# A change to a kernel

A Trainium2 kernel in raw Bass. Each change is traced through the code before it is run; then its result is given, and at the end why.

## The inputs

From the reference program:

~~~python
kernel_name = 'mk_dlrm_tower_d1_rec_r8_6d1f04'
~~~

The reference program's inputs, by name, type and shape:

~~~text
r_dense_features: float32 [2048, 128]
ids: int32 [2048, 26]
tbl_0: float32 [1250, 128]
tbl_1: float32 [125000, 128]
tbl_2: float32 [1000, 128]
tbl_3: float32 [1250, 128]
tbl_4: float32 [12500, 128]
tbl_5: float32 [1000, 128]
tbl_6: float32 [1000, 128]
tbl_7: float32 [12500, 128]
tbl_8: float32 [12500, 128]
tbl_9: float32 [1250, 128]
tbl_10: float32 [1000, 128]
tbl_11: float32 [1250, 128]
tbl_12: float32 [12500, 128]
tbl_13: float32 [1000, 128]
tbl_14: float32 [1000, 128]
tbl_15: float32 [12500, 128]
tbl_16: float32 [1250, 128]
tbl_17: float32 [12500, 128]
tbl_18: float32 [1250, 128]
tbl_19: float32 [12500, 128]
tbl_20: float32 [1000, 128]
tbl_21: float32 [1250, 128]
tbl_22: float32 [1000, 128]
tbl_23: float32 [1000, 128]
tbl_24: float32 [1000, 128]
tbl_25: float32 [1250, 128]
W_top1: float32 [607, 512]
b_top1: float32 [512]
W_top2: float32 [512, 256]
b_top2: float32 [256]
W_top3: float32 [256, 1]
~~~

## The kernel

This version passes the check below.

~~~python
from contextlib import ExitStack
import concourse.bass as bass
from concourse import mybir
ALU = mybir.AluOpType
ACT = mybir.ActivationFunctionType
F32 = mybir.dt.float32
BF16 = mybir.dt.bfloat16
F32R = mybir.dt.float32r
I32 = mybir.dt.int32
U32 = mybir.dt.uint32
P = 128
BATCH = 2048
DIM = 128
TABLES = 26
FEATS = TABLES + 1
FEATS_PAD = 32
LEFT = FEATS - 1
PAIRS = FEATS * (FEATS - 1) // 2
H1, H2 = 512, 256
TILES = BATCH // P
DUOS = TILES // 2
COLS = 2 * P
LANES = 4
QT = P // LANES
QD = 2 * QT
QB = 4
DOT_BANKS = QT // QB
PICK_SETS = [(5, 6), (13, 14), (23, 24)]
PICKED = [f for s in PICK_SETS for f in s]
SETS = len(PICK_SETS)
PICKS = len(PICKED)
PICK_ROWS = 1000
PICK_CHUNKS = 8
PICK_K = PICK_ROWS // PICK_CHUNKS
PARTS = 2
HIGH_BITS = -(1 << 12)
GATHERED = [f for f in range(TABLES) if f not in PICKED]
SLOTS = [0] + [f + 1 for f in GATHERED]
ROW_BUFS = 4
TB = 4
FEAT_BATCHES = -(-len(SLOTS) // TB)
TURN_BATCHES = -(-(LEFT // 2) // TB)
PCHUNKS = 3
PK = PAIRS // PCHUNKS
L1_STEP = TURN_BATCHES + PCHUNKS
L2_STEP = L1_STEP + H1 // P
L3_STEP = L2_STEP + H2 // P
TAIL_STEPS = L3_STEP + 1
PICK_PIECES = 4
BUILD_PIECES = 4
assert PK * PCHUNKS == PAIRS and PICK_K * PICK_CHUNKS == PICK_ROWS
assert FEAT_BATCHES % 2 == 0 and TAIL_STEPS % 2 == 0 and LEFT % 2 == 0
def runs(features):
    found = []
    for at, f in enumerate(features):
        if found and f == found[-1][1] + found[-1][2]:
            found[-1][2] += 1
        else:
            found.append([at, f, 1])
    return found
def pair_base(b):
    return b * (FEATS - 1) - b * (b - 1) // 2
def build(nc, dense, ids, tables, W1, b1, W2, b2, W3, out):
    with ExitStack() as ctx:
        def sb(name, shape, dt=F32):
            return ctx.enter_context(nc.sbuf_tensor(name, shape, dt))
        def ps(name, shape):
            return ctx.enter_context(nc.psum_tensor(name, shape, F32))
        def sem(name):
            return ctx.enter_context(nc.semaphore(name))
        idx = sb("idx", [P, ROW_BUFS, TABLES], I32)
        rows = sb("rows", [P, ROW_BUFS, len(SLOTS), DIM])
        feats = sb("feats", [P, 2, P, FEATS_PAD])
        dots = sb("dots", [P, LEFT, QD])
        pairs = sb("pairs", [QD, LANES, PAIRS])
        pairs_t = sb("pairs_t", [PK, PCHUNKS, COLS])
        dense_t = sb("dense_t", [P, 2, LANES, 2, QT])
        h1 = sb("h1", [P, H1 // P, COLS])
        h2 = sb("h2", [P, H2 // P, COLS])
        narrow = sb("narrow", [P, BATCH])
        y = narrow[FEATS_PAD:FEATS_PAD + 1, :]
        ids_t = narrow[0:2 * PICKS, 0:BATCH // 2].bitcast(BF16)
        spread = narrow[0:2 * PICKS, BATCH // 2:BATCH // 2 + PICKS * P // 2].bitcast(BF16).rearrange("k (t p) -> k t p", t=PICKS)
        ident = sb("ident", [P, P])
        w1_dense = sb("w1_dense", [P, H1])
        w1_dense2 = h1[:, 0:2, :].rearrange("p c s -> p (c s)")
        w1_pairs = sb("w1_pairs", [PK, PCHUNKS, H1])
        w2 = sb("w2", [P, H1 // P, H2])
        w3 = sb("w3", [P, H2 // P])
        bias1 = sb("bias1", [P, H1 // P])
        bias2 = sb("bias2", [P, H2 // P])
        parts = sb("parts", [PICK_K, PICKS, PARTS, PICK_CHUNKS, DIM], F32R)
        onehot = sb("onehot", [PICK_K, 2, PICK_CHUNKS, 2 * COLS], F32R)
        stage = [feats[0:PICK_K, 0, n * QT:(n + 1) * QT, :].rearrange("k (c s) f -> k c (s f)", c=PICK_CHUNKS) for n in range(2)]
        high = [feats[0:PICK_K, 1, n * QT:(n + 1) * QT, :].rearrange("k (c s) f -> k c (s f)", c=PICK_CHUNKS) for n in range(2)]
        spare = dots[:, :, :].rearrange("p b q -> p (b q)")
        ids_all = spare[:, 0:TILES * TABLES].bitcast(I32).rearrange("p (t f) -> p t f", t=TILES)
        spare = spare[:, TILES * TABLES:]
        ids_hl = spare[:, 0:TILES * 2 * PICKS].rearrange("p (t f) -> p t f", t=TILES)
        ids_hi = spare[:, TILES * 2 * PICKS:TILES * 3 * PICKS].bitcast(BF16)[:, 0:TILES * PICKS].rearrange("p (t f) -> p t f", t=TILES)
        row_int = sb("row_int", [P, PICK_CHUNKS], I32)
        row_of = sb("row_of", [P, PICK_CHUNKS])
        feat_ps = [ps(f"feat_ps{k}", [P, TB, P]) for k in range(2)]
        dot_ps = [ps(f"dot_ps{k}", [P, QB, P]) for k in range(2)]
        tail_ps = [ps(f"tail_ps{k}", [P, TB, P]) for k in range(2)]
        ids_ps = ps("ids_ps", [P, 2 * COLS])
        pick_ps = ps("pick_ps", [P, 2, COLS])
        idx_in = [sem(f"idx_in{i}") for i in range(ROW_BUFS)]
        dense_in = [sem(f"dense_in{i}") for i in range(ROW_BUFS)]
        rows_in = [sem(f"rows_in{i}") for i in range(ROW_BUFS)]
        sp_passed = sem("sp_passed")
        pool_passed = sem("pool_passed")
        pe_passed = sem("pe_passed")
        w1_in = sem("w1_in")
        w1p_in = sem("w1p_in")
        w2_in = sem("w2_in")
        small_in = sem("small_in")
        ids_in = sem("ids_in")
        table_in = [sem(f"table_in{k}") for k in range(2)]
        ident_zero = sem("ident_zero")
        ident_ready = sem("ident_ready")
        spread_zero = sem("spread_zero")
        spread_half = sem("spread_half")
        spread_ready = sem("spread_ready")
        row_int_ready = sem("row_int_ready")
        row_of_ready = sem("row_of_ready")
        feats_zero = sem("feats_zero")
        w1_summed = sem("w1_summed")
        ids_hi_ready = sem("ids_hi_ready")
        ids_hl_ready = sem("ids_hl_ready")
        ids_turned = sem("ids_turned")
        ids_t_ready = sem("ids_t_ready")
        high_ready = sem("high_ready")
        high_cut = sem("high_cut")
        low_cut = sem("low_cut")
        feat_done = sem("feat_done")
        dot_done = sem("dot_done")
        tail_done = sem("tail_done")
        spread_done = sem("spread_done")
        pick_done = sem("pick_done")
        feat_out = [sem("feat_out_dve"), sem("feat_out_act")]
        dot_out = sem("dot_out")
        tail_out = [sem("tail_out_act"), sem("tail_out_dve")]
        onehot_ready = sem("onehot_ready")
        pick_out = sem("pick_out")
        y_out = sem("y_out")
        y_v = y.rearrange("o (u i q j) -> o u j i q", u=DUOS, i=2, j=LANES)
        ids_v = ids.rearrange("(g i p) f -> p g i f", p=P, i=ROW_BUFS)
        dense_v = dense.rearrange("(g i p) d -> p g i d", p=P, i=ROW_BUFS)
        block = ctx.enter_context(nc.Block())
        @block.sync
        def _(sp):
            def load_tile(g, i):
                sp.dma_start(idx[:, i, :], ids_v[:, g, i, :] if isinstance(g, int) else
                             ids_v[:, bass.ds(g, 1), i, :].rearrange("p g f -> p (g f)")).then_inc(idx_in[i], 16)
                sp.dma_start(rows[:, i, 0, :], dense_v[:, g, i, :] if isinstance(g, int) else
                             dense_v[:, bass.ds(g, 1), i, :].rearrange("p g d -> p (g d)")).then_inc(dense_in[i], 16)
            def load_table(n):
                if n >= 2:
                    sp.wait_ge(low_cut, n - 1)
                sp.dma_start(stage[n % 2], tables[PICKED[n]].rearrange("(k c) d -> k c d", c=PICK_CHUNKS)
                             ).then_inc(table_in[n % 2], 16)
            load_tile(0, 0)
            sp.dma_start(ids_all, ids.rearrange("(t p) f -> p t f", p=P)).then_inc(ids_in, 16)
            load_table(0)
            load_table(1)
            for i in range(1, ROW_BUFS):
                load_tile(0, i)
            for n in range(2, PICKS):
                load_table(n)
            sp.dma_start(w1_pairs[:, :, :], W1[DIM:DIM + PAIRS, :].rearrange("(c k) n -> k c n", c=PCHUNKS)).then_inc(w1p_in, 16)
            sp.dma_start(w2[:, :, :], W2.rearrange("(c k) n -> k c n", k=P)).then_inc(w2_in, 16)
            with sp.Fori(1, TILES // ROW_BUFS) as g:
                for i in range(ROW_BUFS):
                    sp.wait_ge(feat_done, g * (ROW_BUFS * FEAT_BATCHES) + (i + 1 - ROW_BUFS) * FEAT_BATCHES)
                    sp.sem_inc(sp_passed, 1)
                    load_tile(g, i)
            sp.wait_ge(tail_out[1], DUOS * (TAIL_STEPS // 2) + 1)
            sp.dma_start(out.rearrange("(o s) one -> o (s one)", o=1), y).then_inc(y_out, 16)
            sp.wait_ge(y_out, 16)
        @block.gpsimd
        def _(pool):
            def gather_tile(i):
                for slot, f in enumerate(GATHERED):
                    pool.indirect_dma_start(
                        out=rows[:, i, 1 + slot, :], out_offset=None, in_=tables[f][:, :],
                        in_offset=bass.IndirectOffsetOnAxis(ap=idx[:, i, f:f + 1].bitcast(U32), axis=0),
                    ).then_inc(rows_in[i], 16)
            nc.gpsimd.memset(ident[:, :], 0.0).then_inc(ident_zero, 1)
            nc.gpsimd.memset(spread, 0.0).then_inc(spread_zero, 1)
            nc.gpsimd.iota(row_int[:, :], pattern=[[1, PICK_CHUNKS]], base=0, channel_multiplier=PICK_CHUNKS
                           ).then_inc(row_int_ready, 1)
            pool.wait_ge(ident_zero, 1)
            nc.gpsimd.affine_select(out=ident[:, :], in_=ident[:, :], compare_op=ALU.not_equal, fill=1.0,
                                    base=0, pattern=[[-1, P]], channel_multiplier=1).then_inc(ident_ready, 1)
            for part, before, after in ((0, spread_zero, spread_half), (1, spread_half, spread_ready)):
                pool.wait_ge(before, 1)
                nc.gpsimd.affine_select(out=spread, in_=spread, compare_op=ALU.not_equal, fill=1.0,
                                        base=-part * PICKS, pattern=[[-1, PICKS], [0, P]], channel_multiplier=1
                                        ).then_inc(after, 1)
            for i in range(ROW_BUFS):
                pool.wait_ge(idx_in[i], 16)
                gather_tile(i)
            with pool.Fori(1, TILES // ROW_BUFS) as g:
                for i in range(ROW_BUFS):
                    pool.wait_ge(idx_in[i], (g + 1) * 16)
                    pool.wait_ge(feat_done, g * (ROW_BUFS * FEAT_BATCHES) + (i + 1 - ROW_BUFS) * FEAT_BATCHES)
                    pool.sem_inc(pool_passed, 1)
                    gather_tile(i)
        @block.tensor
        def _(pe):
            def feat_batch(g, buf, b):
                if b == 0:
                    pe.wait_ge(dense_in[buf], (g + 1) * 16)
                    pe.wait_ge(rows_in[buf], (g + 1) * (16 * len(GATHERED)))
                n = buf * FEAT_BATCHES + b
                pe.wait_ge(feat_out[b % 2], g * (ROW_BUFS * FEAT_BATCHES // 2) + n // 2 + 1)
                for s in range(b * TB, min(b * TB + TB, len(SLOTS))):
                    mm = pe.transpose(feat_ps[b % 2][:, s % TB, :], rows[:, buf, s, :], ident[:, :])
                mm.then_inc(feat_done, 1)
            def dot_tile(g, duo, i, next_tile):
                buf = 2 * duo + i
                pe.wait_ge(feat_out[0], g * (ROW_BUFS * FEAT_BATCHES // 2) + (buf + 1) * (FEAT_BATCHES // 2) + 1)
                pe.wait_ge(feat_out[1], g * (ROW_BUFS * FEAT_BATCHES // 2) + (buf + 1) * (FEAT_BATCHES // 2) + 1)
                pe.wait_ge(pick_out, g * (2 * SETS) + (duo + 1) * SETS + 1)
                for k in range(DOT_BANKS):
                    pe.wait_ge(dot_out, g * (ROW_BUFS * DOT_BANKS) + buf * DOT_BANKS + k + 1)
                    for n in range(QB):
                        x = feats[:, i, (k * QB + n) * LANES:(k * QB + n + 1) * LANES, :]
                        mm = pe.matmul(dot_ps[k % 2][:, n, 0:LANES * LEFT], x.rearrange("d s f -> d (s f)"),
                                       x[:, :, 0:LEFT], start=True, stop=True)
                    mm.then_inc(dot_done, 1)
                    if next_tile and k < FEAT_BATCHES:
                        feat_batch(*next_tile, k)
            def spread_ids(u, before, k):
                pe.wait_ge(onehot_ready, before + k + 1)
                pe.sem_inc(pe_passed, 1)
                for t in range(2):
                    cols = slice(u * COLS, (u + 1) * COLS) if isinstance(u, int) else bass.ds(u * COLS, COLS)
                    mm = pe.matmul(ids_ps[:, t * COLS:(t + 1) * COLS], spread[:, 2 * k + t, :], ids_t[:, cols],
                                   start=True, stop=True)
                mm.then_inc(spread_done, 1)
            def pick(duo, before, k, pieces=range(PICK_PIECES)):
                for piece in pieces:
                    if piece == 0:
                        pe.wait_ge(onehot_ready, before + k + 2)
                        pe.wait_ge(pick_out, before + k + 1)
                    t, half = piece // 2, piece % 2
                    for c in range(half * PICK_CHUNKS // 2, (half + 1) * PICK_CHUNKS // 2):
                        for part in range(PARTS):
                            mm = pe.matmul(pick_ps[:, t, :], parts[:, 2 * k + t, part, c, :],
                                           onehot[:, (duo * SETS + k) % 2, c, t * COLS:(t + 1) * COLS],
                                           start=(c == 0 and part == 0), stop=(c == PICK_CHUNKS - 1 and part == PARTS - 1))
                    if piece == PICK_PIECES - 1:
                        mm.then_inc(pick_done, 1)
            def tail_free(g, duo, step):
                pe.wait_ge(tail_out[step % 2], g * TAIL_STEPS + duo * (TAIL_STEPS // 2) + step // 2 + 1)
            def tail_whole(g, duo, steps):
                pe.wait_ge(tail_out[0], g * TAIL_STEPS + duo * (TAIL_STEPS // 2) + (steps + 1) // 2 + 1)
                pe.wait_ge(tail_out[1], g * TAIL_STEPS + duo * (TAIL_STEPS // 2) + steps // 2 + 1)
            def turn(g, duo, m):
                if m == 0:
                    pe.wait_ge(dot_out, g * (ROW_BUFS * DOT_BANKS) + 2 * (duo + 1) * DOT_BANKS + 2)
                tail_free(g, duo, m)
                for h in range(m * TB, min(m * TB + TB, LEFT // 2)):
                    mm = pe.transpose(tail_ps[m % 2][:, h % TB, :], dots[:, 2 * h:2 * h + 2, :], ident[:, :])
                mm.then_inc(tail_done, 1)
            def turn_back(g, duo, c):
                if c == 0:
                    tail_whole(g, duo, TURN_BATCHES)
                m = TURN_BATCHES + c
                tail_free(g, duo, m)
                pe.sem_inc(pe_passed, 1)
                to = tail_ps[m % 2][0:PK, :, :].rearrange("p t s -> p (t s)")
                for j in range(LANES):
                    mm = pe.transpose(to[:, j * QD:(j + 1) * QD], pairs[:, j, c * PK:(c + 1) * PK], ident[0:QD, 0:QD])
                mm.then_inc(tail_done, 1)
            def layer1(g, duo):
                tail_whole(g, duo, L1_STEP)
                for n in range(H1 // P):
                    m = L1_STEP + n
                    tail_free(g, duo, m)
                    to, cols = tail_ps[m % 2][:, 0:2, :], slice(n * P, (n + 1) * P)
                    pe.matmul(to, w1_dense[:, cols], dense_t[:, duo, :, :, :].rearrange("d j i q -> d (j i q)"), start=True, stop=False)
                    for c in range(PCHUNKS):
                        mm = pe.matmul(to, w1_pairs[:, c, cols], pairs_t[:, c, :], start=False, stop=(c == PCHUNKS - 1))
                    mm.then_inc(tail_done, 1)
            def layer2(g, duo):
                tail_whole(g, duo, L2_STEP)
                for n in range(H2 // P):
                    m = L2_STEP + n
                    for c in range(H1 // P):
                        mm = pe.matmul(tail_ps[m % 2][:, 0:2, :], w2[:, c, n * P:(n + 1) * P], h1[:, c, :],
                                       start=(c == 0), stop=(c == H1 // P - 1))
                    mm.then_inc(tail_done, 1)
            def layer3(g, duo):
                tail_whole(g, duo, L3_STEP)
                for c in range(H2 // P):
                    mm = pe.matmul(tail_ps[L3_STEP % 2][0:1, 0:2, :], w3[:, c:c + 1], h2[:, c, :],
                                   start=(c == 0), stop=(c == H2 // P - 1))
                mm.then_inc(tail_done, 1)
            def step(g, duo, ahead):
                u, other, before = g * 2 + duo + 1, 1 - duo, g * (2 * SETS) + (duo + 1) * SETS
                def picks(k, *pieces):
                    if ahead:
                        pick(other, before, k, pieces)
                if ahead:
                    spread_ids(u, before, 0)
                dot_tile(g, duo, 0, (g, 2 * duo + 1))
                if ahead:
                    spread_ids(u, before, 1)
                dot_tile(g, duo, 1, (g + duo, 2 * other) if ahead else None)
                if ahead:
                    spread_ids(u, before, 2)
                picks(0, 0, 1)
                turn(g, duo, 0)
                turn(g, duo, 1)
                picks(0, 2)
                turn(g, duo, 2)
                turn(g, duo, 3)
                picks(0, 3)
                turn_back(g, duo, 0)
                turn_back(g, duo, 1)
                picks(1, 0)
                turn_back(g, duo, 2)
                picks(1, 1, 2)
                layer1(g, duo)
                picks(1, 3)
                layer2(g, duo)
                picks(2, 0, 1, 2, 3)
                layer3(g, duo)
            pe.sem_inc(pick_done, 2)
            pe.wait_ge(ident_ready, 1)
            pe.wait_ge(ids_hl_ready, 2)
            for m in range(TILES // TB):
                if m >= 2:
                    pe.wait_ge(ids_t_ready, m - 1)
                for t in range(TB):
                    mm = pe.transpose(tail_ps[m % 2][0:2 * PICKS, t, :], ids_hl[:, m * TB + t, :], ident[:, :])
                mm.then_inc(ids_turned, 1)
            pe.wait_ge(ids_t_ready, TILES // TB)
            pe.wait_ge(spread_ready, 1)
            spread_ids(0, 0, 0)
            for k in range(SETS):
                if k + 1 < SETS:
                    spread_ids(0, 0, k + 1)
                pe.wait_ge(high_cut, 2 * (k + 1))
                pe.wait_ge(low_cut, 2 * (k + 1))
                pick(0, 0, k)
            pe.wait_ge(feats_zero, 1)
            pe.wait_ge(w1_summed, 1)
            pe.wait_ge(w1p_in, 16)
            pe.wait_ge(w2_in, 16)
            pe.wait_ge(small_in, 48)
            for b in range(FEAT_BATCHES):
                feat_batch(0, 0, b)
            with pe.Fori(0, DUOS // 2 - 1) as g:
                step(g, 0, True)
                step(g, 1, True)
            step(DUOS // 2 - 1, 0, True)
            step(DUOS // 2 - 1, 1, False)
        def feat_views(i, b):
            features = SLOTS[b * TB:b * TB + TB]
            for at, f, n in runs(features):
                yield feats[:, i, :, f:f + n].rearrange("d s f -> d f s"), feat_ps[b % 2][:, at:at + n, :]
        def dot_views(i, k, j):
            at, low = i * QT + k * QB, FEATS_PAD * j
            return (dots[low:low + FEATS_PAD, :, at:at + QB],
                    dot_ps[k % 2][low:low + FEATS_PAD, :, j * LEFT:(j + 1) * LEFT].rearrange("a n b -> a b n"))
        def turn_views(m):
            for b in range(2 * m * TB, min(2 * m * TB + 2 * TB, LEFT)):
                low = QD * (b % 2)
                src = tail_ps[m % 2][low:low + QD, (b // 2) % TB, :].rearrange("p (j a) -> p j a", j=LANES)
                yield pairs[:, :, pair_base(b):pair_base(b) + LEFT - b], src[:, :, b + 1:FEATS]
        def turn_back_views(m):
            return pairs_t[:, m - TURN_BATCHES, :], tail_ps[m % 2][0:PK, 0:2, :].rearrange("p t s -> p (t s)")
        def layer_views(m):
            src = tail_ps[m % 2][:, 0:2, :].rearrange("p t s -> p (t s)")
            if m < L2_STEP:
                n = m - L1_STEP
                return h1[:, n, :], src, bias1[:, n:n + 1]
            n = m - L2_STEP
            return h2[:, n, :], src, bias2[:, n:n + 1]
        @block.vector
        def _(dve):
            def features(g, buf, b):
                dve.wait_ge(feat_done, g * (ROW_BUFS * FEAT_BATCHES) + buf * FEAT_BATCHES + b + 1)
                i = buf % 2
                if b == 0:
                    nc.vector.tensor_copy(dense_t[:, buf // 2, :, i, :], feat_ps[0][:, 0, :].rearrange("d (q j) -> d j q", j=LANES))
                for to, src in feat_views(i, b):
                    last = nc.vector.tensor_copy(to, src)
                last.then_inc(feat_out[0], 1)
            def build_onehot(duo, before, k, chunks=range(PICK_CHUNKS)):
                for c in chunks:
                    if c == 0:
                        dve.wait_ge(spread_done, before + k + 1)
                        dve.wait_ge(pick_done, before + k + 1)
                    last = nc.vector.tensor_scalar(onehot[:, (duo * SETS + k) % 2, c, :], ids_ps[0:PICK_K, :],
                                                   row_of[0:PICK_K, c:c + 1], None, ALU.is_equal)
                    if c == PICK_CHUNKS - 1:
                        last.then_inc(onehot_ready, 1)
            def tail(g, duo, m):
                dve.wait_ge(tail_done, g * (2 * TAIL_STEPS) + duo * TAIL_STEPS + m + 1)
                if m < TURN_BATCHES:
                    for to, src in turn_views(m):
                        last = nc.vector.tensor_copy(to, src)
                elif m < L1_STEP:
                    last = nc.vector.tensor_copy(*turn_back_views(m))
                elif m < L3_STEP:
                    to, src, bias = layer_views(m)
                    last = nc.vector.tensor_scalar(to, src, bias, 0.0, ALU.add, ALU.max)
                else:
                    u = g * 2 + duo
                    to = y_v[:, u, :, :, :] if isinstance(u, int) else \
                        y_v[:, bass.ds(u, 1), :, :, :].rearrange("o u j i q -> o (u j) i q")
                    src = tail_ps[m % 2][0:1, 0:2, :].rearrange("o t s -> o (t s)")
                    last = nc.vector.tensor_copy(to, src.rearrange("o (j i q) -> o j i q", j=LANES, i=2))
                last.then_inc(tail_out[1], 1)
            def step(g, duo, ahead):
                other, before = 1 - duo, g * (2 * SETS) + (duo + 1) * SETS
                for i, follows in ((0, (g, 2 * duo + 1)), (1, (g + duo, 2 * other) if ahead else None)):
                    for b in range(0, FEAT_BATCHES, 2):
                        if follows:
                            features(*follows, b)
                        if ahead:
                            build_onehot(other, before, i, range(b * PICK_CHUNKS // FEAT_BATCHES, (b + 2) * PICK_CHUNKS // FEAT_BATCHES))
                for m in range(1, TAIL_STEPS, 2):
                    tail(g, duo, m)
                    piece = (m - TURN_BATCHES + 1) // 2
                    if ahead and 0 <= piece < BUILD_PIECES:
                        build_onehot(other, before, 2, range(piece * PICK_CHUNKS // BUILD_PIECES, (piece + 1) * PICK_CHUNKS // BUILD_PIECES))
            for s in (feat_out[0], tail_out[1], onehot_ready):
                dve.sem_inc(s, 1)
            dve.wait_ge(row_int_ready, 1)
            nc.vector.tensor_copy(row_of[:, :], row_int[:, :]).then_inc(row_of_ready, 1)
            dve.wait_ge(ids_in, 16)
            for k, (f, _) in enumerate(PICK_SETS):
                last = nc.vector.tensor_copy(ids_hi[:, :, 2 * k:2 * k + 2], ids_all[:, :, f:f + 2])
            last.then_inc(ids_hi_ready, 1)
            dve.wait_ge(ids_hi_ready, 1)
            nc.vector.tensor_copy(ids_hl[:, :, 0:PICKS], ids_hi[:, :, :]).then_inc(ids_hl_ready, 1)
            for k, (f, _) in enumerate(PICK_SETS):
                last = nc.vector.tensor_tensor(ids_hl[:, :, PICKS + 2 * k:PICKS + 2 * k + 2], ids_all[:, :, f:f + 2],
                                               ids_hi[:, :, 2 * k:2 * k + 2], ALU.subtract)
            last.then_inc(ids_hl_ready, 1)
            for m in range(TILES // TB):
                dve.wait_ge(ids_turned, m + 1)
                nc.vector.tensor_copy(ids_t[:, m * TB * P:(m + 1) * TB * P],
                                      tail_ps[m % 2][0:2 * PICKS, :, :].rearrange("p t s -> p (t s)")).then_inc(ids_t_ready, 1)
            dve.wait_ge(row_of_ready, 1)
            for k in range(SETS):
                build_onehot(0, 0, k)
                for n in (2 * k, 2 * k + 1):
                    dve.wait_ge(table_in[n % 2], 16 * (k + 1))
                    if k:
                        dve.wait_ge(high_cut, n - 1)
                        dve.wait_ge(low_cut, n - 1)
                    nc.vector.tensor_scalar(high[n % 2].bitcast(I32), stage[n % 2].bitcast(I32), HIGH_BITS, None,
                                            ALU.bitwise_and).then_inc(high_ready, 1)
                for n in (2 * k, 2 * k + 1):
                    dve.wait_ge(high_ready, n + 1)
                    nc.vector.tensor_tensor(parts[:, n, 1, :, :], stage[n % 2], high[n % 2], ALU.subtract).then_inc(low_cut, 1)
            dve.wait_ge(low_cut, PICKS)
            dve.wait_ge(high_cut, PICKS)
            nc.vector.memset(feats[:, :, :, FEATS:FEATS_PAD], 0.0).then_inc(feats_zero, 1)
            dve.wait_ge(w1_in, 32)
            nc.vector.tensor_tensor(w1_dense[:, :], w1_dense[:, :], w1_dense2, ALU.add).then_inc(w1_summed, 1)
            for b in range(0, FEAT_BATCHES, 2):
                features(0, 0, b)
            with dve.Fori(0, DUOS // 2 - 1) as g:
                step(g, 0, True)
                step(g, 1, True)
            step(DUOS // 2 - 1, 0, True)
            step(DUOS // 2 - 1, 1, False)
        @block.scalar
        def _(act):
            def features(g, buf, b):
                act.wait_ge(feat_done, g * (ROW_BUFS * FEAT_BATCHES) + buf * FEAT_BATCHES + b + 1)
                for to, src in feat_views(buf % 2, b):
                    last = nc.scalar.copy(to, src)
                last.then_inc(feat_out[1], 1)
            def tile_dots(g, duo, i, next_tile):
                for k in range(DOT_BANKS):
                    act.wait_ge(dot_done, g * (ROW_BUFS * DOT_BANKS) + (2 * duo + i) * DOT_BANKS + k + 1)
                    for j in range(LANES):
                        last = nc.scalar.copy(*dot_views(i, k, j))
                    last.then_inc(dot_out, 1)
                    if next_tile and k < FEAT_BATCHES and k % 2 == 1:
                        features(*next_tile, k)
            def picked(before, k):
                act.wait_ge(pick_done, before + k + 3)
                f = 1 + PICK_SETS[k][0]
                nc.scalar.copy(feats[:, :, :, f:f + 2].rearrange("d i s f -> d f i s"),
                               pick_ps[:, :, :].rearrange("d f (i s) -> d f i s", i=2)).then_inc(pick_out, 1)
            def tail(g, duo, *steps):
                for m in steps:
                    act.wait_ge(tail_done, g * (2 * TAIL_STEPS) + duo * TAIL_STEPS + m + 1)
                    if m < TURN_BATCHES:
                        for to, src in turn_views(m):
                            last = nc.scalar.copy(to, src)
                    elif m < L1_STEP:
                        last = nc.scalar.copy(*turn_back_views(m))
                    else:
                        to, src, bias = layer_views(m)
                        last = nc.scalar.activation(to, src, ACT.Relu, bias=bias)
                    last.then_inc(tail_out[0], 1)
            def step(g, duo, ahead):
                before = g * (2 * SETS) + (duo + 1) * SETS
                tile_dots(g, duo, 0, (g, 2 * duo + 1))
                tile_dots(g, duo, 1, (g + duo, 2 - 2 * duo) if ahead else None)
                tail(g, duo, 0, 2)
                if ahead:
                    picked(before, 0)
                tail(g, duo, 4, 6, 8, 10)
                if ahead:
                    picked(before, 1)
                tail(g, duo, 12)
                if ahead:
                    picked(before, 2)
            act.dma_start(w1_dense[:, :], W1[0:DIM, :]).then_inc(w1_in, 16)
            act.dma_start(w1_dense2, W1[DIM + PAIRS:, :]).then_inc(w1_in, 16)
            with nc.allow_non_contiguous_dma(reason="1024 words of biases and of the last layer"):
                act.dma_start(bias1[:, :], b1.rearrange("(c p) -> p c", p=P)).then_inc(small_in, 16)
                act.dma_start(bias2[:, :], b2.rearrange("(c p) -> p c", p=P)).then_inc(small_in, 16)
                act.dma_start(w3[:, :], W3.rearrange("(c p) one -> p (c one)", p=P)).then_inc(small_in, 16)
            for s, n in ((feat_out[1], 1), (dot_out, 2), (tail_out[0], 1), (pick_out, 1)):
                act.sem_inc(s, n)
            for n in range(PICKS):
                act.wait_ge(high_ready, n + 1)
                nc.scalar.copy(parts[:, n, 0, :, :], high[n % 2]).then_inc(high_cut, 1)
            act.wait_ge(feats_zero, 1)
            for k in range(SETS):
                picked(0, k)
            for b in range(1, FEAT_BATCHES, 2):
                features(0, 0, b)
            with act.Fori(0, DUOS // 2 - 1) as g:
                step(g, 0, True)
                step(g, 1, True)
            step(DUOS // 2 - 1, 0, True)
            step(DUOS // 2 - 1, 1, False)
_TABLE_NAMES = [f"tbl_{f}" for f in range(TABLES)]
def kernel(**inputs):
    import numpy as _np
    import concourse.bacc as _bacc
    from concourse.bass_utils import run_bass_kernel_spmd as _run
    nc = _bacc.Bacc("TRN2", target_bir_lowering=False, num_devices=1)
    arrays, d = {}, {}
    for name in ["r_dense_features", "ids", *_TABLE_NAMES, "W_top1", "b_top1", "W_top2", "b_top2", "W_top3"]:
        a = _np.ascontiguousarray(inputs[name])
        arrays["in_" + name] = a
        d[name] = nc.dram_tensor("in_" + name, a.shape, mybir.dt.from_np(a.dtype), kind="ExternalInput").ap()
    out = nc.dram_tensor("out_y", (BATCH, 1), F32, kind="ExternalOutput").ap()
    build(nc, d["r_dense_features"], d["ids"], [d[t] for t in _TABLE_NAMES], d["W_top1"], d["b_top1"], d["W_top2"],
          d["b_top2"], d["W_top3"], out)
    return _run(nc, [arrays], core_ids=[0]).results[0]["out_y"]
~~~

## The check

Each version is built for the chip and then run in the instruction-level simulator with its race detector on. The run must end, and the outputs must be finite and agree with the reference within bounds. A version can fail by a data race, a semaphore race, a deadlock, NaN or inf, wrong values, a read of memory that it has not written, or a refusal by the build. The simulator fills memory that was never written with NaN and refuses most reads of bytes that still belong to an earlier tile. The race detector takes semaphore waits and drains, with what follows from them, as order. Queue order serves between TensorE's matmuls and transposes, except in the row-tile case below; on another engine it does not order a compute instruction's write after an earlier compute instruction's read, whatever the distance. It also counts as data races, when nothing orders them, two engines on one PSUM bank and 32-partition quadrant, reads included; two matmuls from different row tiles of one tiling mode into one bank and quadrant; and two Pool instructions in which different Q7 cores both read or both write the same 16 partitions, the cores being counted from each operand's start partition. A wait on an engine's compute instruction covers its earlier compute instructions. Most reads of SBUF or PSUM bytes last written under another tensor's name are refused, padding included.

## Change 1, to the kernel above

~~~diff
--- before.py
+++ after.py
@@ -25,6 +25,7 @@
 QD = 2 * QT
 QB = 4
 DOT_BANKS = QT // QB
+STAT = (LANES - 1) * FEATS_PAD + LEFT
 PICK_SETS = [(5, 6), (13, 14), (23, 24)]
 PICKED = [f for s in PICK_SETS for f in s]
 SETS = len(PICK_SETS)
@@ -47,6 +48,8 @@
 L3_STEP = L2_STEP + H2 // P
 TAIL_STEPS = L3_STEP + 1
 PICK_PIECES = 4
+DVE_CHUNKS = 4
+ACT_CHUNKS = PICK_CHUNKS - DVE_CHUNKS
 BUILD_PIECES = 4
 assert PK * PCHUNKS == PAIRS and PICK_K * PICK_CHUNKS == PICK_ROWS
 assert FEAT_BATCHES % 2 == 0 and TAIL_STEPS % 2 == 0 and LEFT % 2 == 0
@@ -91,8 +94,10 @@
         bias2 = sb("bias2", [P, H2 // P])
         parts = sb("parts", [PICK_K, PICKS, PARTS, PICK_CHUNKS, DIM], F32R)
         onehot = sb("onehot", [PICK_K, 2, PICK_CHUNKS, 2 * COLS], F32R)
-        stage = [feats[0:PICK_K, 0, n * QT:(n + 1) * QT, :].rearrange("k (c s) f -> k c (s f)", c=PICK_CHUNKS) for n in range(2)]
-        high = [feats[0:PICK_K, 1, n * QT:(n + 1) * QT, :].rearrange("k (c s) f -> k c (s f)", c=PICK_CHUNKS) for n in range(2)]
+        scratch = [feats[0:PICK_K, n // 4, n % 4 * QT:(n % 4 + 1) * QT, :].rearrange("k (c s) f -> k c (s f)", c=PICK_CHUNKS)
+                   for n in range(8)]
+        stage, high = scratch[0:PICKS], scratch[PICKS:PICKS + 2]
+        apart = [h1[0:PICK_K, 2:4, :].rearrange("k c s -> k (c s)"), h2[0:PICK_K, 0:2, :].rearrange("k c s -> k (c s)")]
         spare = dots[:, :, :].rearrange("p b q -> p (b q)")
         ids_all = spare[:, 0:TILES * TABLES].bitcast(I32).rearrange("p (t f) -> p t f", t=TILES)
         spare = spare[:, TILES * TABLES:]
@@ -100,6 +105,7 @@
         ids_hi = spare[:, TILES * 2 * PICKS:TILES * 3 * PICKS].bitcast(BF16)[:, 0:TILES * PICKS].rearrange("p (t f) -> p t f", t=TILES)
         row_int = sb("row_int", [P, PICK_CHUNKS], I32)
         row_of = sb("row_of", [P, PICK_CHUNKS])
+        minus_row = sb("minus_row", [P, PICK_CHUNKS])
         feat_ps = [ps(f"feat_ps{k}", [P, TB, P]) for k in range(2)]
         dot_ps = [ps(f"dot_ps{k}", [P, QB, P]) for k in range(2)]
         tail_ps = [ps(f"tail_ps{k}", [P, TB, P]) for k in range(2)]
@@ -116,7 +122,7 @@
         w2_in = sem("w2_in")
         small_in = sem("small_in")
         ids_in = sem("ids_in")
-        table_in = [sem(f"table_in{k}") for k in range(2)]
+        table_in = [sem(f"table_in{n}") for n in range(PICKS)]
         ident_zero = sem("ident_zero")
         ident_ready = sem("ident_ready")
         spread_zero = sem("spread_zero")
@@ -124,6 +130,9 @@
         spread_ready = sem("spread_ready")
         row_int_ready = sem("row_int_ready")
         row_of_ready = sem("row_of_ready")
+        minus_row_ready = sem("minus_row_ready")
+        apart_ready = sem("apart_ready")
+        act_onehot_ready = sem("act_onehot_ready")
         feats_zero = sem("feats_zero")
         w1_summed = sem("w1_summed")
         ids_hi_ready = sem("ids_hi_ready")
@@ -137,6 +146,7 @@
         dot_done = sem("dot_done")
         tail_done = sem("tail_done")
         spread_done = sem("spread_done")
+        act_spread_done = sem("act_spread_done")
         pick_done = sem("pick_done")
         feat_out = [sem("feat_out_dve"), sem("feat_out_act")]
         dot_out = sem("dot_out")
@@ -156,18 +166,13 @@
                 sp.dma_start(rows[:, i, 0, :], dense_v[:, g, i, :] if isinstance(g, int) else
                              dense_v[:, bass.ds(g, 1), i, :].rearrange("p g d -> p (g d)")).then_inc(dense_in[i], 16)
             def load_table(n):
-                if n >= 2:
-                    sp.wait_ge(low_cut, n - 1)
-                sp.dma_start(stage[n % 2], tables[PICKED[n]].rearrange("(k c) d -> k c d", c=PICK_CHUNKS)
-                             ).then_inc(table_in[n % 2], 16)
+                sp.dma_start(stage[n], tables[PICKED[n]].rearrange("(k c) d -> k c d", c=PICK_CHUNKS)).then_inc(table_in[n], 16)
             load_tile(0, 0)
             sp.dma_start(ids_all, ids.rearrange("(t p) f -> p t f", p=P)).then_inc(ids_in, 16)
-            load_table(0)
-            load_table(1)
-            for i in range(1, ROW_BUFS):
-                load_tile(0, i)
-            for n in range(2, PICKS):
+            for n in range(PICKS):
                 load_table(n)
+                if n + 1 < ROW_BUFS:
+                    load_tile(0, n + 1)
             sp.dma_start(w1_pairs[:, :, :], W1[DIM:DIM + PAIRS, :].rearrange("(c k) n -> k c n", c=PCHUNKS)).then_inc(w1p_in, 16)
             sp.dma_start(w2[:, :, :], W2.rearrange("(c k) n -> k c n", k=P)).then_inc(w2_in, 16)
             with sp.Fori(1, TILES // ROW_BUFS) as g:
@@ -227,7 +232,7 @@
                     pe.wait_ge(dot_out, g * (ROW_BUFS * DOT_BANKS) + buf * DOT_BANKS + k + 1)
                     for n in range(QB):
                         x = feats[:, i, (k * QB + n) * LANES:(k * QB + n + 1) * LANES, :]
-                        mm = pe.matmul(dot_ps[k % 2][:, n, 0:LANES * LEFT], x.rearrange("d s f -> d (s f)"),
+                        mm = pe.matmul(dot_ps[k % 2][0:STAT, n, 0:LANES * LEFT], x.rearrange("d s f -> d (s f)")[:, 1:1 + STAT],
                                        x[:, :, 0:LEFT], start=True, stop=True)
                     mm.then_inc(dot_done, 1)
                     if next_tile and k < FEAT_BATCHES:
@@ -263,7 +268,7 @@
                     pe.wait_ge(dot_out, g * (ROW_BUFS * DOT_BANKS) + 2 * (duo + 1) * DOT_BANKS + 2)
                 tail_free(g, duo, m)
                 for h in range(m * TB, min(m * TB + TB, LEFT // 2)):
-                    mm = pe.transpose(tail_ps[m % 2][:, h % TB, :], dots[:, 2 * h:2 * h + 2, :], ident[:, :])
+                    mm = pe.transpose(tail_ps[m % 2][:, h % TB, 0:STAT], dots[0:STAT, 2 * h:2 * h + 2, :], ident[0:STAT, 0:STAT])
                 mm.then_inc(tail_done, 1)
             def turn_back(g, duo, c):
                 if c == 0:
@@ -329,6 +334,11 @@
                 layer2(g, duo)
                 picks(2, 0, 1, 2, 3)
                 layer3(g, duo)
+            def spread_for_act(k):
+                to = tail_ps[k % 2].rearrange("p t s -> p (t s)")
+                for t in range(2):
+                    mm = pe.matmul(to[:, t * COLS:(t + 1) * COLS], spread[:, 2 * k + t, :], ids_t[:, 0:COLS], start=True, stop=True)
+                mm.then_inc(act_spread_done, 1)
             pe.sem_inc(pick_done, 2)
             pe.wait_ge(ident_ready, 1)
             pe.wait_ge(ids_hl_ready, 2)
@@ -341,9 +351,14 @@
             pe.wait_ge(ids_t_ready, TILES // TB)
             pe.wait_ge(spread_ready, 1)
             spread_ids(0, 0, 0)
+            spread_for_act(0)
+            spread_for_act(1)
             for k in range(SETS):
                 if k + 1 < SETS:
                     spread_ids(0, 0, k + 1)
+                pe.wait_ge(act_onehot_ready, (k + 1) * ACT_CHUNKS)
+                if k + 2 < SETS:
+                    spread_for_act(k + 2)
                 pe.wait_ge(high_cut, 2 * (k + 1))
                 pe.wait_ge(low_cut, 2 * (k + 1))
                 pick(0, 0, k)
@@ -365,13 +380,13 @@
                 yield feats[:, i, :, f:f + n].rearrange("d s f -> d f s"), feat_ps[b % 2][:, at:at + n, :]
         def dot_views(i, k, j):
             at, low = i * QT + k * QB, FEATS_PAD * j
-            return (dots[low:low + FEATS_PAD, :, at:at + QB],
-                    dot_ps[k % 2][low:low + FEATS_PAD, :, j * LEFT:(j + 1) * LEFT].rearrange("a n b -> a b n"))
+            return (dots[low:low + LEFT, :, at:at + QB],
+                    dot_ps[k % 2][low:low + LEFT, :, j * LEFT:(j + 1) * LEFT].rearrange("a n b -> a b n"))
         def turn_views(m):
             for b in range(2 * m * TB, min(2 * m * TB + 2 * TB, LEFT)):
                 low = QD * (b % 2)
                 src = tail_ps[m % 2][low:low + QD, (b // 2) % TB, :].rearrange("p (j a) -> p j a", j=LANES)
-                yield pairs[:, :, pair_base(b):pair_base(b) + LEFT - b], src[:, :, b + 1:FEATS]
+                yield pairs[:, :, pair_base(b):pair_base(b) + LEFT - b], src[:, :, b:LEFT]
         def turn_back_views(m):
             return pairs_t[:, m - TURN_BATCHES, :], tail_ps[m % 2][0:PK, 0:2, :].rearrange("p t s -> p (t s)")
         def layer_views(m):
@@ -391,14 +406,14 @@
                 for to, src in feat_views(i, b):
                     last = nc.vector.tensor_copy(to, src)
                 last.then_inc(feat_out[0], 1)
-            def build_onehot(duo, before, k, chunks=range(PICK_CHUNKS)):
+            def build_onehot(duo, before, k, chunks, final=PICK_CHUNKS - 1):
                 for c in chunks:
                     if c == 0:
                         dve.wait_ge(spread_done, before + k + 1)
                         dve.wait_ge(pick_done, before + k + 1)
                     last = nc.vector.tensor_scalar(onehot[:, (duo * SETS + k) % 2, c, :], ids_ps[0:PICK_K, :],
                                                    row_of[0:PICK_K, c:c + 1], None, ALU.is_equal)
-                    if c == PICK_CHUNKS - 1:
+                    if c == final:
                         last.then_inc(onehot_ready, 1)
             def tail(g, duo, m):
                 dve.wait_ge(tail_done, g * (2 * TAIL_STEPS) + duo * TAIL_STEPS + m + 1)
@@ -434,6 +449,7 @@
                 dve.sem_inc(s, 1)
             dve.wait_ge(row_int_ready, 1)
             nc.vector.tensor_copy(row_of[:, :], row_int[:, :]).then_inc(row_of_ready, 1)
+            nc.vector.tensor_scalar(minus_row[:, :], row_int[:, :], -1.0, None, ALU.mult).then_inc(minus_row_ready, 1)
             dve.wait_ge(ids_in, 16)
             for k, (f, _) in enumerate(PICK_SETS):
                 last = nc.vector.tensor_copy(ids_hi[:, :, 2 * k:2 * k + 2], ids_all[:, :, f:f + 2])
@@ -450,17 +466,17 @@
                                       tail_ps[m % 2][0:2 * PICKS, :, :].rearrange("p t s -> p (t s)")).then_inc(ids_t_ready, 1)
             dve.wait_ge(row_of_ready, 1)
             for k in range(SETS):
-                build_onehot(0, 0, k)
+                build_onehot(0, 0, k, range(DVE_CHUNKS), DVE_CHUNKS - 1)
                 for n in (2 * k, 2 * k + 1):
-                    dve.wait_ge(table_in[n % 2], 16 * (k + 1))
+                    dve.wait_ge(table_in[n], 16)
                     if k:
                         dve.wait_ge(high_cut, n - 1)
                         dve.wait_ge(low_cut, n - 1)
-                    nc.vector.tensor_scalar(high[n % 2].bitcast(I32), stage[n % 2].bitcast(I32), HIGH_BITS, None,
+                    nc.vector.tensor_scalar(high[n % 2].bitcast(I32), stage[n].bitcast(I32), HIGH_BITS, None,
                                             ALU.bitwise_and).then_inc(high_ready, 1)
                 for n in (2 * k, 2 * k + 1):
                     dve.wait_ge(high_ready, n + 1)
-                    nc.vector.tensor_tensor(parts[:, n, 1, :, :], stage[n % 2], high[n % 2], ALU.subtract).then_inc(low_cut, 1)
+                    nc.vector.tensor_tensor(parts[:, n, 1, :, :], stage[n], high[n % 2], ALU.subtract).then_inc(low_cut, 1)
             dve.wait_ge(low_cut, PICKS)
             dve.wait_ge(high_cut, PICKS)
             nc.vector.memset(feats[:, :, :, FEATS:FEATS_PAD], 0.0).then_inc(feats_zero, 1)
@@ -526,9 +542,25 @@
                 act.dma_start(w3[:, :], W3.rearrange("(c p) one -> p (c one)", p=P)).then_inc(small_in, 16)
             for s, n in ((feat_out[1], 1), (dot_out, 2), (tail_out[0], 1), (pick_out, 1)):
                 act.sem_inc(s, n)
-            for n in range(PICKS):
-                act.wait_ge(high_ready, n + 1)
-                nc.scalar.copy(parts[:, n, 0, :, :], high[n % 2]).then_inc(high_cut, 1)
+            act.wait_ge(minus_row_ready, 1)
+            for k in range(SETS):
+                act.wait_ge(act_spread_done, k + 1)
+                if k >= 2:
+                    act.wait_ge(pick_done, k + 1)
+                for c in range(DVE_CHUNKS, PICK_CHUNKS, 2):
+                    for e in (c, c + 1):
+                        n = k * ACT_CHUNKS + e - DVE_CHUNKS
+                        if n >= 2:
+                            act.wait_ge(act_onehot_ready, n - 1)
+                        nc.scalar.activation(apart[e % 2], tail_ps[k % 2][0:PICK_K, :, :].rearrange("k t s -> k (t s)"), ACT.Square, bias=minus_row[0:PICK_K, e:e + 1]
+                                             ).then_inc(apart_ready, 1)
+                    for e in (c, c + 1):
+                        act.wait_ge(apart_ready, k * ACT_CHUNKS + e - DVE_CHUNKS + 1)
+                        nc.scalar.activation(onehot[:, k % 2, e, :], apart[e % 2], ACT.Relu, bias=1.0, scale=-1.0
+                                             ).then_inc(act_onehot_ready, 1)
+                for n in (2 * k, 2 * k + 1):
+                    act.wait_ge(high_ready, n + 1)
+                    nc.scalar.copy(parts[:, n, 0, :, :], high[n % 2]).then_inc(high_cut, 1)
             act.wait_ge(feats_zero, 1)
             for k in range(SETS):
                 picked(0, k)
~~~

### Trace

1. The hunks, in order.
 - Constants: STAT = 3*32+26 = 122; DVE_CHUNKS = 4, ACT_CHUNKS = 4.
 - `stage` becomes six blocks and `high` two blocks of `feats`. `apart` is placed in `h1[0:125, 2:4]` and `h2[0:125, 0:2]`. `minus_row` is new.
 - Semaphores: `table_in` grows to six; `minus_row_ready`, `apart_ready`, `act_onehot_ready` and `act_spread_done` are new.
 - The SP queue loads all tables without waits.
 - `dot_tile` writes `dot_ps[0:122]` from columns 1..122 of x. `turn` transposes `dots[0:STAT]`.
 - PE gains `spread_for_act` into `tail_ps`, plus a wait on `act_onehot_ready`.
 - `dot_views` copies LEFT = 26 partitions per lane instead of 32. `turn_views` reads `b:LEFT`.
 - DVE's first builds cover chunks 0..3. ACT builds chunks 4..7 by Square and Relu.

2. Scratch geometry. A block is 32 samples x 32 = 1024 words, which is 8 chunks x 128. Blocks 0..3 lie in half 0 of `feats` and 4..7 in half 1, so stage 0..5 and high 6, 7 are disjoint. Each stage has one DMA and one semaphore, waited at 16, and nothing accessed those bytes before. The removed `low_cut` wait guarded reuse of a stage, which no longer occurs. Reuse of `high` at n=2 waits `high_cut`>=1 and `low_cut`>=1, and at n=5 both >=4. The memset of `feats` follows `low_cut`>=6 and `high_cut`>=6. Closed.

3. Could PE and ACT block each other at the start? PE passes spread_ids(0), then spread_for_act(0) and (1), so `act_spread_done` = 2. DVE builds four chunks and `onehot_ready` = 2, which releases spread_ids(1). ACT does its four chunks and `act_onehot_ready` = 4. spread_for_act(2) then writes `tail_ps[0]`, whose four Squares have all finished. ACT's copies bring `high_cut` to 2, DVE brings `low_cut` to 2, and pick 0 raises `pick_done` from 2 to 3. That meets ACT's wait at k=2 (>=3) and DVE's wait for the same onehot buffer. At k=2 PE waits for 12, and ACT produces 12. No cycle.

4. Is `apart` reused too early? For n=2, ACT waits `act_onehot_ready`>=1, so the Relu of n=0 has read `apart[0]`. For n=4 it waits >=3, covering the Relu of n=2 on the same buffer. For n=11 it waits >=10, covering n=9. Each Relu waits `apart_ready` for its own number. Layer 1 later overwrites h1 chunks 2 and 3, and layer 2 overwrites h2, only after `tail_done`, which PE raises after having waited for 12. `w1_dense2` uses h1 chunks 0 and 1. Closed.

5. Are ACT's one-hot values right? Square(id - row) is an exact integer below 2^20, and 1 minus it is 1 at equality and at most 0 elsewhere, so Relu gives 1 or 0. Row 8k+e comes from `minus_row`, written before `minus_row_ready`. ACT and DVE read different banks (`tail_ps` and `ids_ps`). PE waits for both semaphores before pick. The bias 1.0 and the direct `tail_ps[k % 2].rearrange` are builder forms; nothing printed refuses them.

6. Does the shifted stationary operand keep the pairs right? Output partition 32j+a holds column 32j+a+1, which is feature a+1 of sample j. The last is 121, holding 96+26: feature 26. `turn_views` reads a = b..25, giving features b+1..26 and 26-b values, equal to the width of the target slice. For b=0 that is 26, for b=25 it is 1. Values are right where they are written.

7. Who writes all that `turn` reads? It reads `dots[0:STAT, 2 * h:2 * h + 2, :]`, partitions 0..121 without a gap. The copies write `dots[low:low + LEFT, :, at:at + QB]` with low = 0, 32, 64, 96: partitions 0..25, 32..57, 64..89 and 96..121. Partitions 26..31, 58..63 and 90..95 are inside the read and no copy writes them. Before the change, 32 partitions per lane covered them.

8. Does an earlier writer of `dots` fill those gaps? The table of ids covers words 0..415 on all 128 partitions. `ids_hl` covers 416..607. `ids_hi` begins at 608 and its 96 BF16 values take 48 words, to 655. A row of `dots` has 26*64 = 1664 words. Words 656..1663 have no other writer, and no memset of `dots` is present.

9. By hand: h=0 reads words 0..127, where gap rows hold old ids under the same tensor. h=4 reads 512..639, still old data. h=5 reads 640..767, and words 656..767 on partitions 26..31 were never written. h=12, the last, reads 1536..1663, wholly unwritten in the gaps. With TB = 4, h=5 falls in `turn(g, duo, 1)` of the first step, on every schedule.

10. Could the read be harmless? In a pure move the gap values end in columns 26..31, 58..63 and 90..95 of each transposed slice, and `turn_views` selects only a < 26, so they would never reach `pairs`. Yet the operand itself includes unwritten bytes, which the check names as a failure. The Trainium skill's tensor engine page describes the transpose as `in.T @ identity`; were it evaluated as products, NaN times 0 would also spoil the wanted columns. Neither reading makes the bytes written.

11. The other changed places. `turn` writes columns 0:122 of `tail_ps`, and the highest column used is 96+25 = 121. `dot_ps` is written on 0..121 and read only within that. DVE later overwrites ACT's onehot chunks behind `pick_done`, which follows PE's wait on ACT. These close.

12. Forecast: the start-up handshakes hold. The certain fault is the first step's second turn batch, where the transpose takes gap partitions of `dots` whose words from 656 on were never written. It is expected as a read of unwritten memory. The same NaN reported as a non-finite value is the nearest alternative, and a pass requires both a pure move and a checker that overlooks the operand.

Verdict before the run: it reads memory that it has not written, or goes out of bounds (chance of passing: 10 in 100).

### Result

The version passed the check.

## Why change 1 passed

A near version failed with a data race:

~~~text
PsumBankConflict: PSUM bank conflict (core 0): DVE READ(ids_ps) and the earlier Activation READ(ids_ps) both use PSUM bank 6, partitions 0-31, and nothing orders them: the earlier instruction is Activation instruction #7 and engine DVE is only synchronized with Activation instructions through #0.
Prior Instruction I-2647 : ACT Activation out=[dt.float32@h2_set:[[512, 125], [1, 512]]] in=[dt.float32@ids_ps_set:[[512, 125], [1, 512]], dt.float32@minus_row_set+5:[[8, 125], [1, 1]], 1, 0] func=ActivationFunctionType.Square  update:S[apart_ready]++1
[cut]
~~~

From that version to this one (the hunks that bear on the fault; one other is left out):

~~~diff
--- before.py
+++ after.py
@@ -146,4 +147,5 @@
         tail_done = sem("tail_done")
         spread_done = sem("spread_done")
+        act_spread_done = sem("act_spread_done")
         pick_done = sem("pick_done")
         feat_out = [sem("feat_out_dve"), sem("feat_out_act")]
@@ -333,4 +335,9 @@
                 picks(2, 0, 1, 2, 3)
                 layer3(g, duo)
+            def spread_for_act(k):
+                to = tail_ps[k % 2].rearrange("p t s -> p (t s)")
+                for t in range(2):
+                    mm = pe.matmul(to[:, t * COLS:(t + 1) * COLS], spread[:, 2 * k + t, :], ids_t[:, 0:COLS], start=True, stop=True)
+                mm.then_inc(act_spread_done, 1)
             pe.sem_inc(pick_done, 2)
             pe.wait_ge(ident_ready, 1)
@@ -345,8 +352,12 @@
             pe.wait_ge(spread_ready, 1)
             spread_ids(0, 0, 0)
+            spread_for_act(0)
+            spread_for_act(1)
             for k in range(SETS):
-                pe.wait_ge(act_onehot_ready, k + 1)
                 if k + 1 < SETS:
                     spread_ids(0, 0, k + 1)
+                pe.wait_ge(act_onehot_ready, (k + 1) * ACT_CHUNKS)
+                if k + 2 < SETS:
+                    spread_for_act(k + 2)
                 pe.wait_ge(high_cut, 2 * (k + 1))
                 pe.wait_ge(low_cut, 2 * (k + 1))
@@ -534,15 +545,18 @@
             act.wait_ge(minus_row_ready, 1)
             for k in range(SETS):
-                act.wait_ge(spread_done, k + 1)
+                act.wait_ge(act_spread_done, k + 1)
                 if k >= 2:
                     act.wait_ge(pick_done, k + 1)
                 for c in range(DVE_CHUNKS, PICK_CHUNKS, 2):
                     for e in (c, c + 1):
-                        nc.scalar.activation(apart[e % 2], ids_ps[0:PICK_K, :], ACT.Square, bias=minus_row[0:PICK_K, e:e + 1]
+                        n = k * ACT_CHUNKS + e - DVE_CHUNKS
+                        if n >= 2:
+                            act.wait_ge(act_onehot_ready, n - 1)
+                        nc.scalar.activation(apart[e % 2], tail_ps[k % 2][0:PICK_K, :, :].rearrange("k t s -> k (t s)"), ACT.Square, bias=minus_row[0:PICK_K, e:e + 1]
                                              ).then_inc(apart_ready, 1)
                     for e in (c, c + 1):
-                        act.wait_ge(apart_ready, k * (PICK_CHUNKS - DVE_CHUNKS) + e - DVE_CHUNKS + 1)
-                        last = nc.scalar.activation(onehot[:, k % 2, e, :], apart[e % 2], ACT.Relu, bias=1.0, scale=-1.0)
-                last.then_inc(act_onehot_ready, 1)
+                        act.wait_ge(apart_ready, k * ACT_CHUNKS + e - DVE_CHUNKS + 1)
+                        nc.scalar.activation(onehot[:, k % 2, e, :], apart[e % 2], ACT.Relu, bias=1.0, scale=-1.0
+                                             ).then_inc(act_onehot_ready, 1)
                 for n in (2 * k, 2 * k + 1):
                     act.wait_ge(high_ready, n + 1)
~~~

The riskiest new access is ACT's Square. In the near version it read `ids_ps[0:PICK_K, :]` after `act.wait_ge(spread_done, k + 1)`. DVE's `build_onehot` reads the same tensor after waiting on the same semaphore, and nothing ordered the two readers. The message names the pair: an ACT Square with `minus_row_set+5` (e = 5, k = 0, output `h2_set`) and a DVE read, both on bank 6. The check counts two engines on one bank and quadrant as a race, reads included. The Trainium skill's PSUM page measures the same collision on trn2.

Here `spread_for_act` puts a copy in `tail_ps[k % 2]`, so ACT and DVE read different banks. PE's refill of `tail_ps[0]` for k = 2 follows `pe.wait_ge(act_onehot_ready, (k + 1) * ACT_CHUNKS)`, that is 4, which covers all four Squares of k = 0.

The narrowed `dots` copies also hold. Gap partitions 26..31, 58..63 and 90..95 hold NaN from word 656 on, and `turn` moves it into the same-numbered columns of `tail_ps`. `turn_views` reads only `src[:, :, b:LEFT]`, a < 26 in each lane. That the transpose moves values without mixing them is the likely reading of the pass; its behaviour with NaN on the chip is not run.

The trace in hindsight. Steps 7 to 9 count the gaps correctly: `dots[0:STAT, 2 * h:2 * h + 2, :]` takes in partitions that `dots[low:low + LEFT, :, at:at + QB]` never writes. Step 10 went wrong. It took the check's "a read of memory that it has not written" to refuse such an operand in itself, and this transpose's operand was not refused.

Its own observation decides the case: a transpose carries partition p to column p, and `src[:, :, b:LEFT]` skips columns 26..31, 58..63 and 90..95. Step 10 also raised NaN times 0 from `in.T @ identity`. The same skill page calls it a MATMUL with `transpose_mode` on, and the PSUM page says transposes write the input dtype uncast; the run shows no spread of NaN. Step 12 then called the fault certain.

Steps 3, 4 and 5 recount correctly, and step 5 names the separate banks that the near version lacked.

To carry over. When a copy feeding a TensorE transpose is narrowed, follow each unwritten partition to its output column and check whether any later view reads that column. When a second engine is given a share of the work, check that it does not read the first one's PSUM bank without an ordering wait.
